# A change to a kernel

A Trainium2 kernel in raw Bass for eight cores. Each change is traced through the code before it is run; then its result is given, and at the end why.

## The inputs

From the reference program:

~~~python
kernel_name = 'mk_vit_tower_d1_tok_img1024_r4_29ede4'
~~~

The reference program's inputs, by name, type and shape, before any split over the cores:

~~~text
x: float32 [32, 3, 256, 256]
L0_tok_scharr: float32 [2, 1, 3, 3]
L0_attn_Wq: float32 [256, 1024]
L0_attn_Wk: float32 [256, 1024]
L0_attn_Wv: float32 [256, 1024]
L0_attn_W_pre_th: float32 [16, 16]
L0_attn_W_post_th: float32 [16, 16]
L0_attn_mem_k: float32 [16, 4, 64]
L0_attn_mem_v: float32 [16, 4, 64]
L0_attn_head_scale_params: float32 [1, 16, 1, 1]
L0_attn_Wg: float32 [256, 1024]
L0_attn_bg: float32 [1024]
L0_attn_Wo: float32 [1024, 256]
L0_ffn_w1: float32 [256, 1024]
L0_ffn_b1: float32 [1024]
L0_ffn_w2: float32 [1024, 256]
L0_ffn_b2: float32 [256]
~~~

## The kernel

This version passes the check below. Parts that the changes do not touch are left out, as marked.

~~~python
from contextlib import ExitStack
import concourse.bass as bass
from concourse import mybir
F32 = mybir.dt.float32
ALU = mybir.AluOpType
ACT = mybir.ActivationFunctionType
AXIS = mybir.AxisListType
P = 128
GRAY = (0.2989, 0.587, 0.114)
LN_EPS = 1e-5
NORM_EPS = 1e-12
QK_SCALE = 10.0
TOPK = 64
MASKED = -1e30
AHEAD = 2
WARM_UP = 10
TAKEN = -3e38
FIRST_SCHEDULE = {
    0: (("cur", "softmax"), ("first", "first_k", 1, 0), ("first", "first_sum_q", 1), ("first", "first_k", 1, 1),
        ("first", "first_turn_q", 1)),
    1: (("cur", "softmax"), ("first", "first_sum_k", 1), ("first", "dots1", 0, 4), ("first", "first_turn_k", 1),
        ("first", "dots1", 4, 6)),
    2: (("cur", "softmax"), ("first", "dots1", 6, 16)),
    3: (("cur", "softmax"), ("first", "weights", 0), ("first", "first_k_rows", 1)),
    4: (("cur", "softmax"), ("next", "load_x"), ("cur", "v", 0, 1)),
    5: (("cur", "softmax"), ("cur", "keep_h"), ("cur", "gate", 0, 1), ("cur", "v", 1, 3)),
    6: (("next", "gray"), ("cur", "softmax")),
    7: (("cur", "gate", 1, 2), ("cur", "softmax"), ("cur", "v", 3, 5), ("cur", "gate", 2, 3),
        ("next", "edges", 0, 1), ("cur", "gate", 3, 4)),
    8: (("cur", "softmax"), ("next", "edges", 1, 2), ("next", "moments"), ("next", "norm1"), ("next", "xn_t")),
    9: (("cur", "softmax"), ("next", "q", 0, 2)),
    10: (("cur", "softmax"), ("next", "q", 2, 4), ("next", "k", 0, 1)),
    11: (("next", "sum_q"), ("cur", "softmax"), ("next", "k", 1, 2), ("next", "turn_q"), ("next", "k", 2, 4),
        ("next", "root_q", 1, 2), ("next", "root_q", 0, 1), ("next", "sum_k")),
    12: (("next", "turn_k"), ("next", "root_k", 0, 2), ("cur", "softmax"), ("next", "dots1", 0, 12), ("next", "k_rows"),
        ("next", "dots1", 12, 16)),
    13: (("next", "dots0", 0, 2), ("cur", "softmax"), ("next", "dots0", 2, 4), ("first", "scale_wo", 0),
        ("next", "dots0", 4, 8)),
    14: (("cur", "softmax"),),
    15: (("cur", "softmax"),),
}
SCHEDULE = {
    0: (("prev", "values", 0, 3), ("cur", "softmax"), ("prev", "values", 3, 4), ("prev", "gate_heads", 0, 3),
        ("prev", "move_h"), ("prev", "gate_heads", 3, 4), ("next", "load_x"), ("cur", "v", 0, 1), ("next", "gray")),
    1: (("cur", "v", 1, 4), ("cur", "softmax"), ("cur", "keep_h")),
    2: (("cur", "softmax"), ("cur", "v", 4, 5), ("next", "edges", 0, 1)),
    3: (("cur", "softmax"), ("next", "edges", 1, 2)),
    4: (("cur", "gate", 0, 1), ("cur", "softmax"), ("next", "moments"), ("cur", "gate", 1, 2), ("next", "norm1"),
        ("cur", "gate", 2, 4), ("next", "xn_t")),
    5: (("cur", "softmax"),),
    6: (("prev", "project"), ("cur", "softmax")),
    7: (("cur", "softmax"), ("next", "q", 0, 1)),
    8: (("prev", "add_project"), ("next", "q", 1, 3), ("cur", "softmax"), ("prev", "norm2"), ("next", "q", 3, 4)),
    9: (("cur", "softmax"), ("next", "k", 0, 1), ("next", "sum_q")),
    10: (("next", "turn_q"), ("next", "root_q", 1, 2), ("next", "root_q", 0, 1), ("cur", "softmax"), ("next", "k", 1, 4)),
    11: (("cur", "softmax"), ("next", "sum_k"), ("prev", "xn2_t"), ("next", "turn_k"), ("next", "root_k", 0, 1)),
    12: (("cur", "softmax"), ("prev", "add_b2"), ("prev", "ffn_up", 0, 1), ("next", "dots1", 0, 8),
        ("next", "root_k", 1, 2), ("next", "dots1", 8, 16)),
    13: (("cur", "softmax"), ("next", "k_rows"), ("next", "dots0", 0, 4), ("prev", "ffn_up", 1, 2),
        ("next", "dots0", 4, 8)),
    14: (("cur", "softmax"), ("prev", "ffn_up", 2, 4)),
    15: (("prev", "ffn_down", 0, 2), ("cur", "softmax"), ("prev", "add_output")),
}
LAST_SCHEDULE = {
    0: (("prev", "values", 0, 1), ("prev", "gate_heads", 0, 1), ("prev", "values", 1, 2),
        ("prev", "gate_heads", 1, 2), ("cur", "softmax"), ("prev", "values", 2, 4), ("cur", "v", 0, 1)),
    1: (("prev", "gate_heads", 2, 3), ("cur", "softmax")),
    2: (("cur", "softmax"), ("prev", "move_h"), ("prev", "gate_heads", 3, 4)),
    3: (("cur", "keep_h"), ("cur", "gate", 0, 1), ("cur", "softmax")),
    4: (("cur", "softmax"), ("cur", "gate", 1, 2), ("cur", "v", 1, 2), ("cur", "gate", 2, 3), ("cur", "v", 2, 4)),
    5: (("cur", "softmax"),),
    6: (("cur", "softmax"), ("prev", "project")),
    7: (("prev", "add_project"), ("cur", "softmax")),
    8: (("cur", "v", 4, 5), ("cur", "softmax")),
    9: (("cur", "softmax"),),
    10: (("cur", "softmax"), ("prev", "norm2")),
    11: (("cur", "gate", 3, 4), ("own", "own_values", 0), ("prev", "xn2_t"), ("prev", "add_b2"), ("cur", "softmax")),
    12: (("cur", "softmax"), ("own", "own_project", 0)),
    13: (("own", "own_norm", 0), ("cur", "softmax"), ("prev", "ffn_up", 0, 4), ("prev", "ffn_down", 0, 1)),
    14: (("cur", "softmax"), ("prev", "ffn_down", 1, 2), ("own", "own_xn_t", 0), ("prev", "add_output"),
        ("own", "own_b2", 0)),
    15: (("own", "own_up", 0), ("own", "own_down", 0), ("cur", "softmax")),
}
OWN_STEPS = ("own_values", "own_project", "own_norm", "own_xn_t", "own_b2", "own_up", "own_down")
FIRST_STEPS = (("first_edges", 0), ("first_moments", 0), ("first_norm", 0), ("first_edges", 1), ("first_xn_t", 0),
               ("first_moments", 1), ("first_q", 0, 0), ("first_q", 0, 1), ("first_norm", 1), ("first_k", 0, 0),
               ("first_sum_q", 0), ("first_k", 0, 1), ("mem_k", 0), ("first_turn_q", 0), ("first_xn_t", 1),
               ("first_sum_k", 0), ("first_q", 1, 0), ("first_turn_k", 0), ("dots0", 0, 8), ("first_k_rows", 0),
               ("first_q", 1, 1))
class Tally:
    def __init__(self, eng):
        self.eng, self.seen = eng, {}
    def __call__(self, sem, events=1):
        self.seen[sem.name] = (sem, self.seen.get(sem.name, (sem, 0))[1] + events)
        return self.seen[sem.name][1]
    def peek(self, sem, events=1):
        return self.seen.get(sem.name, (sem, 0))[1] + events
def vit_layer(nc, x, scharr, Wq, Wk, Wv, W_pre, W_post, mem_k, mem_v, head_scale, Wg, bg, Wo, w1, b1, w2, b2, out):
    B, C, N, D = x.shape
    H, MEM, DH = mem_k.shape
    HD = H * DH
    KT = D // P
    TT = N // P
    FT = HD // P
    WF = w1.shape[1] // P
    J = MEM + N
    R = P // H
    NB = N // R
    NP = NB // 2
    J0 = MEM + P
    I1 = P - R
    REST = J - 2 * P
    assert H * R == P and TT == 2 and KT == 2 and 2 * DH == P and WF == FT == 8 and 0 < REST <= R
    def cols(b):
        return MEM + R * (b + 1)
    ORDER = [p for n in range(NP // 2) for p in (NP - 1 - n, n)]
    LAST_ORDER = ORDER[:5] + [6, 4, 7, 2, 5, 3, 9, 11, 8, 10, 12]
    assert NP == 16 and sorted(LAST_ORDER) == sorted(ORDER)
    FIRST_ORDER = [2, 6, 4, 3, 0, 5, 1, 15, 13, 14, 11, 12, 9, 10, 8, 7]
    assert sorted(FIRST_ORDER) == sorted(ORDER) and FIRST_ORDER[-1] == ORDER[-1] and LAST_ORDER[:AHEAD + 2] == ORDER[:AHEAD + 2]
    def later(s, n, order):
        return ((s + n) % NP, order if s + n < NP else ORDER)
    def before(s, order):
        return (s - 1, order) if s else (NP - 1, ORDER)
    def new_tile(s, order):
        return all((p < NP // 2) != (order[s] < NP // 2) for p in order[:s])
    def score_parts(p):
        n = cols(2 * p + 1)
        return [(0, (0, 1), n)] if 2 * n <= 512 else [(0, (0,), n - R), (n - R, (1,), n)]
    def negated(p):
        return any(plan(2 * p + k)[0] == "low" for k in range(2))
    def plan(b):
        n = cols(b)
        if n <= TOPK:
            return "all", 0, 0
        drop = n - TOPK
        low = drop // 8 + 1
        return ("low", low, drop % 8) if low < 8 else ("top", TOPK // 8, 7)
    with ExitStack() as ctx:
        def sb(name, shape):
            return ctx.enter_context(nc.sbuf_tensor(name, shape, F32))
        def sem(name):
            return ctx.enter_context(nc.semaphore(name))
# ... lines 144 to 166 left out
        xn_t = sb("xn_t", [P, KT, J])
        xn2_t = sb("xn2_t", [P, KT, N])
        out_sb = xn2_t
        q_t = sb("q_t", [P, FT, N])
        k_t = sb("k_t", [P, FT, J])
        v_sb = sb("v_sb", [P, 2, HD])
        gate_t = sb("gate_t", [P, FT, N])
        wide = sb("wide", [P, FT, N])
        dots0 = sb("dots0", [P, H, J0])
        dots1 = sb("dots1", [P, H, J])
        by_row = sb("by_row", [P, 2, 2, J])
        scores = sb("scores", [P, 4, 2, J])
# ... lines 179 to 187 left out
        shift = sb("shift", [P, 2, TT])
        root_q = sb("root_q", [P, TT, H])
        root_k = sb("root_k", [P, TT, H])
        k_rows = sb("k_rows", [P, N])
        top8 = sb("top8", [P, 2, 2, 8])
        cut8 = sb("cut8", [P, 2, 2, 8])
# ... lines 194 to 203 left out
        sum_rows = {"q": x_in[:, 1, 0], "k": x_in[:, 1, 1]}
        mix_in = dots1[:, 7, 0:2 * H].rearrange("p (n h) -> p n h", h=H)
        head_scale_in = xn2_t[:, 0, 0:FT]
        head_scale_all = xn2_t[:, 0, H:2 * H]
        bias_in = dots1[0:2 * FT, 4, 0:P]
        gray_w = dots1[:, 8, 0:1]
        roots = {"q": root_q, "k": root_k}
        v_rest = edge_hi[0:REST, :]
        pt_rest = edge_lo[0:REST].rearrange("p a b c -> p (a b c)")[:, 0:H * R].rearrange("p (h r) -> p h r", h=H)
        banks = [ctx.enter_context(nc.psum_tensor(f"bank{i}", [P, 512], F32)) for i in range(4)]
        score_ps = [ctx.enter_context(nc.psum_tensor(f"score_ps{i}", [P, 512], F32)) for i in range(2)]
        pt_ps = [ctx.enter_context(nc.psum_tensor(f"pt_ps{i}", [P, 512], F32)) for i in range(2)]
# ... lines 216 to 272 left out
        out_stored = sem("out_stored")
        by_row_here = [sem(f"by_row_here{i}") for i in range(2)]
        by_row_scaled = [sem(f"by_row_scaled{i}") for i in range(2)]
        by_row_free = [sem(f"by_row_free{i}") for i in range(2)]
# ... lines 277 to 287 left out
        ONE_BANK = ("project", "xn_t", "xn2_t", "sum_q", "sum_k", "turn_q", "turn_k", "k_rows", "own_project", "own_xn_t", "own_down")
        TWO_BANKS = ("first_edges", "own_values", "own_up")
        CHUNKS = ("values", "v", "gate", "edges", "q", "k", "dots1", "dots0", "ffn_up")
        HALF_BANK = ("first_q", "first_k")
        TILE_BANK = ("mem_k", "first_xn_t", "first_sum_q", "first_sum_k", "first_turn_q", "first_turn_k", "first_k_rows")
        def units(whose, step, *part):
            if step in ONE_BANK or step == "ffn_down" and part[0] == 0:
                return [step]
            if step in TWO_BANKS:
                return [f"{step}.{n}" if whose == "own" else f"{step}.{part[0]}.{n}" for n in range(2)]
            if step in TILE_BANK:
                return [f"{step}.{part[0]}"]
            if step in HALF_BANK:
                return [f"{step}.{part[0]}.{part[1]}"]
            return [f"{'first_' if whose == 'first' else ''}{step}.{n}" for n in range(*part)] if step in CHUNKS else []
        def rotate(steps, among=(0, 1, 2, 3)):
            names = [u for step in steps for u in units(*step)]
            return {u: among[n % len(among)] for n, u in enumerate(names)}
        def slots(schedule):
            return [step for s in range(NP) for step in schedule[s]]
        FILL = [("first", *step) for step in FIRST_STEPS]
        TAIL = [("own", step, 1) for step in OWN_STEPS]
        BANK = {}
        def bank(u):
            return banks[BANK[u]]
        def run(prologue, background, core, after=None):
            def steps(todo, i):
                for whose, step, *part in todo:
                    background(step, None if whose == "first" else i, *part)
            def batch(first, last, i):
                order, schedule = (FIRST_ORDER, FIRST_SCHEDULE) if first else (LAST_ORDER, LAST_SCHEDULE) if last else (ORDER, SCHEDULE)
                BANK.update(rotate(slots(schedule)))
                for s in range(NP):
                    core(s, order, first, last)
                    steps(schedule[s], i)
            BANK.update(rotate(FILL))
            prologue()
            steps(FILL, None)
            core(None, FIRST_ORDER, True, False)
            batch(True, False, 0)
            for i in range(1, B - 1):
# ... lines 329 to 333 left out
        def hurried(step, t):
            return step == "first_norm" or step == "own_norm" and t == TT - 1
        def load_halo(eng, image):
            for dx in range(3):
                lo, hi = max(0, 1 - dx), min(D, D + 1 - dx)
                eng.dma_start(halo[dx:dx + 3 * C - 2:3, :, lo:hi], image[:, P - 1:P + 1, lo + dx - 1:hi + dx - 1]
                              ).then_inc(halo_here, 16)
        @block.sync
        def _(sp):
            tally = Tally(sp)
            def prologue():
                for r in range(2):
                    sp.sem_inc(by_row_free[r], 1)
                with nc.allow_non_contiguous_dma(reason="weights of a few hundred words, once"):
                    sp.dma_start(dots1[:, 3, 0:18],
                                   scharr.rearrange("a b c d -> (a b c d)").partition_broadcast(P)).then_inc(loaded_filters, 16)
                    sp.wait_ge(zeroed, tally(zeroed))
# ... lines 351 to 372 left out
            def regroup(s, order):
                r = s % 2
                p = order[s]
                if new_tile(s, order):
                    sp.wait_ge(dots_ready, tally(dots_ready))
                sp.wait_ge(by_row_free[r], tally(by_row_free[r]))
                n = cols(2 * p + 1)
                for k in range(2):
                    b = 2 * p + k
                    src = dots0 if b < NB // 2 else dots1
                    i0 = R * (b % (NB // 2))
                    sp.dma_start(by_row[:, r, k, 0:n], src[i0:i0 + R, :, 0:n]).then_inc(by_row_here[r], 16)
            def background(step, i, lo=0, hi=1):
                if step == "load_x":
                    sp.wait_ge(halo_free, tally(halo_free))
                    load_halo(sp, x[i + 1])
                if step == "own_down":
                    sp.wait_ge(out_ready, tally(out_ready))
                    sp.dma_start(out[i, P * lo:P * lo + P], h_new[:, lo]).then_inc(out_stored, 16)
                if step == "add_output":
                    sp.wait_ge(out_ready, tally(out_ready))
                    sp.dma_start(out[i - 1].rearrange("(t p) d -> p t d", p=P), out_sb[:]).then_inc(out_stored, 16)
            def core(s, order, first, last):
                if s is None:
                    for n in range(AHEAD + 2):
                        regroup(n, order)
                elif s + AHEAD + 2 < NP or not last:
                    regroup(*later(s, AHEAD + 2, order))
            run(prologue, background, core)
        @block.gpsimd
        def _(pool):
            tally = Tally(pool)
            def chain(ins):
                ins.then_inc(pool_step, 1)
                pool.wait_ge(pool_step, tally(pool_step))
            def make_gray():
                pool.wait_ge(x_here, tally(x_here, 16))
                inner = gray[:, :, 1:D + 1]
                chain(pool.tensor_scalar(inner, x_in[:, 0], GRAY[0], 1.0, ALU.mult, ALU.mult))
                for c in (1, 2):
                    chain(pool.tensor_scalar(x_in[:, c], x_in[:, c], GRAY[c], 1.0, ALU.mult, ALU.mult))
                    chain(pool.tensor_tensor(inner, inner, x_in[:, c], ALU.add))
                pool.sem_inc(gray_ready, 1)
                pool.sem_inc(x_used, 1)
# ... lines 417 to 469 left out
            def normalise_prepare(w, t0=0, t1=TT):
                pool.wait_ge(mv_ready, tally(mv_ready, t1 - t0))
                rs, sh = rstd[:, w, t0:t1], shift[:, w, t0:t1]
                chain(pool.tensor_scalar(rs, mv[:, w, t0:t1, 1], LN_EPS, 1.0, ALU.add, ALU.mult))
                chain(pool.tensor_tensor(rs, rs, power[:].to_broadcast([P, t1 - t0]), ALU.pow))
                chain(pool.tensor_tensor(sh, mv[:, w, t0:t1, 0], rs, ALU.mult))
                chain(pool.tensor_scalar(sh, sh, -1.0, 1.0, ALU.mult, ALU.mult))
                pool.sem_inc(rstd_ready, 1)
            def inverse_root(norms):
                chain(pool.tensor_scalar(norms, norms, NORM_EPS * NORM_EPS, 1.0, ALU.max, ALU.mult))
                chain(pool.tensor_tensor(norms, norms, power[:].to_broadcast([P, H]), ALU.pow))
            def spread_root(t):
                inverse_root(root_k[:, t])
                chain(pool.tensor_scalar(k_spread[:, t].rearrange("p (r h) -> p r h", h=H),
                                         root_k[:, t].unsqueeze(1).to_broadcast([P, R, H]), 1.0, 1.0, ALU.mult, ALU.mult))
            def mask_future(s, order):
                pool.wait_ge(scores_copied, tally(scores_copied))
                for k in range(2):
                    n = cols(2 * order[s] + k)
                    own = scores[:, s % 4, k, n - R:n]
                    pool.tensor_tensor(own, own, future[:], ALU.subtract if negated(order[s]) else ALU.add).then_inc(scores_ready, 1)
            def scale_rows(s, order):
                r = s % 2
                n = cols(2 * order[s] + 1)
                if s == 0 or order is FIRST_ORDER and new_tile(s, order):
                    pool.wait_ge(k_rows_ready, tally(k_rows_ready))
                pool.wait_ge(by_row_here[r], tally(by_row_here[r], 32))
                keys = by_row[:, r, :, MEM:n]
                ins = pool.tensor_tensor(keys, keys, k_rows[:, 0:n - MEM].unsqueeze(1).to_broadcast([P, 2, n - MEM]), ALU.mult)
# ... lines 499 to 504 left out
            def core(s, order, first, last):
                if s is None:
                    scale_rows(0, order)
                    for n in range(AHEAD):
                        scale_rows(n + 1, order)
                        mask_future(n, order)
                    return
                if s + AHEAD < NP or not last:
                    mask_future(*later(s, AHEAD, order))
                if s + AHEAD + 1 < NP or not last:
                    scale_rows(*later(s, AHEAD + 1, order))
# ... lines 516 to 576 left out
        def _(pe):
            tally = Tally(pe)
            holder = {}
            def take_bank(u):
                holder[BANK[u]] = u
                pe.wait_ge(bank_free[BANK[u]], tally(bank_free[BANK[u]]))
                return bank(u)
            def copied(u):
                if holder[BANK[u]] == u:
                    pe.wait_ge(bank_free[BANK[u]], tally.peek(bank_free[BANK[u]]))
            def prologue():
                for k in range(2):
                    pe.sem_inc(score_free[k], 1)
                    pe.sem_inc(pt_free[k], 1)
                for i in range(4):
                    pe.sem_inc(bank_free[i], 1)
                pe.wait_ge(warm_ready, tally(warm_ready))
                for n in range(WARM_UP):
                    pe.matmul(score_ps[0][:, 0:D], warm[:, 0:P], warm, start=True, stop=True)
            def constants():
                pe.wait_ge(const_pe, tally(const_pe))
                ps = take_bank("mem_k.0")
                pe.transpose(ps[:, H * MEM:H * MEM + 2 * FT], bias_in, ident[0:2 * FT, 0:2 * FT])
                pe.transpose(ps[:, 0:H * MEM], dots0[0:H * MEM, 0, 0:P], ident[0:H * MEM, 0:H * MEM]
                             ).then_inc(pe_act[BANK["mem_k.0"]], 1)
            def score_products(s, order):
                r = s % 2
                p = order[s]
                pe.wait_ge(by_row_scaled[r], tally(by_row_scaled[r]))
                pe.wait_ge(score_free[r], tally(score_free[r]))
                for at, ks, n in score_parts(p):
                    mm = pe.matmul(score_ps[r][:, at:at + len(ks) * n], pre_mix[:], by_row[:, r, ks[0]:ks[-1] + 1, 0:n],
                                   start=True, stop=True)
                mm.then_inc(score_full[r], 1)
            def post_products(s, order):
                for k in range(2):
                    b = 2 * order[s] + k
                    n = cols(b)
                    pe.wait_ge(mix_ready, tally(mix_ready))
                    pe.wait_ge(pt_free[k], tally(pt_free[k]))
                    tiles = [(j, min(j + P, n)) for j in range(0, n, P)]
                    for t, (j0, j1) in enumerate(tiles):
                        last_mm = pe.matmul(pt_ps[k][0:j1 - j0, P * t:P * t + P], probs[:, s % 2, k, j0:j1], mix_n[:, s % 2, k, :],
                                            start=True, stop=True)
                    last_mm.then_inc(pt_full[k], 1)
            def core(s, order, first, last):
                if s is None:
                    for n in range(AHEAD):
                        score_products(n, order)
                    return
                if not (s == 0 and first):
                    post_products(*before(s, order))
                if s + AHEAD < NP or not last:
                    score_products(*later(s, AHEAD, order))
# ... lines 631 to 645 left out
            def project():
                for g in range(FT // 2):
                    copied(f"values.{g}")
                ps = take_bank("project")
                for t in range(TT):
                    for f in range(FT):
                        mm = pe.matmul(ps[:, D * t:D * t + D], heads_t[:, f, P * t:P * t + P], wo_sb[:, f, :],
                                       start=(f == 0), stop=(f == FT - 1))
                mm.then_inc(pe_dve[BANK["project"]], 1)
            def features(name, w, src, lo, hi):
                for u in range(lo, hi):
                    ps = take_bank(f"{name}.{u}")
                    for e in range(2):
                        f = 2 * u + e
                        for c in range(KT):
                            mm = pe.matmul(ps[:, N * e:N * e + N], w[:, c, P * f:P * f + P], src[:, c],
                                           start=(c == 0), stop=(c == KT - 1))
                    mm.then_inc(pe_act[BANK[f"{name}.{u}"]], 1)
            def sums_of_squares(u, of, t0, t1):
                ps = take_bank(u)
                toks = slice(P * t0, P * t1)
                for half in range(2):
                    sel = head_sel[:, 2 - 2 * half:34 - 2 * half]
                    for g in range(4):
                        mm = pe.matmul(ps[32 * g:32 * g + 32, toks], sel, squares[of][:, 4 * half + g, toks],
                                       start=(half == 0), stop=(half == 1))
                mm.then_inc(pe_act[BANK[u]], 1)
            def turn_sums(u, of, t0, t1):
                pe.wait_ge(sum_rows_ready, tally(sum_rows_ready))
                ps = take_bank(u)
                for t in range(t0, t1):
                    mm = pe.transpose(ps[:, P * t:P * t + P], sum_rows[of][:, P * t:P * t + P], ident[:])
                mm.then_inc(pe_act[BANK[u]], 1)
            def transposes(u, dst_act):
                ps = take_bank(u)
                for c in range(KT):
                    for t in range(TT):
                        mm = pe.transpose(ps[:, N * c + P * t:N * c + P * t + P], xn[:, t, P * c:P * c + P], ident[:])
                mm.then_inc(dst_act[BANK[u]], 1)
            def dots(name, t, heads, n):
                ps = take_bank(name)
                for at, h in enumerate(heads):
                    rows = slice(DH * (h % 2), DH * (h % 2) + DH)
                    mm = pe.matmul(ps[:, n * at:n * at + n], q_t[rows, h // 2, P * t:P * t + P], k_t[rows, h // 2, 0:n],
                                   start=True, stop=True)
                mm.then_inc(pe_act[BANK[name]], 1)
# ... lines 692 to 710 left out
            def own_product(u, src, w, t, before_it):
                ps = take_bank(u)
                for f in range(FT):
                    if f % (FT // 2) == 0:
                        copied(f"{before_it}.{2 * f // FT}")
                    mm = pe.matmul(ps[:, 0:D], src[:, f, P * t:P * t + P], w[:, f, :], start=(f == 0), stop=(f == FT - 1))
                mm.then_inc(pe_dve[BANK[u]], 1)
            def background(step, i, lo=0, hi=1):
# ... lines 719 to 722 left out
                if step in ("own_xn_t", "first_xn_t"):
                    here = xn_ready if step == "own_xn_t" and lo == 0 else xn_tile
                    pe.wait_ge(here, tally(here))
                    u = f"{step}.{lo}" if step == "first_xn_t" else step
# ... lines 727 to 741 left out
                if step == "own_down":
                    own_product(step, q_t, w2_sb, lo, "own_up")
                if step == "dots1":
                    for h in range(lo, hi):
                        copied(f"first_k.1.{h // 8}" if i is None else f"k.{h // 4}")
                        dots(f"first_dots1.{h}" if i is None else f"dots1.{h}", 1, [h], J)
                if step == "values":
                    values(lo, hi)
# ... lines 750 to 766 left out
                if step == "gate":
                    features("gate", wg_sb, xn_t[:, :, MEM:J], lo, hi)
                if step == "xn2_t":
                    pe.wait_ge(xn_ready, tally(xn_ready, 2))
                    transposes("xn2_t", pe_act)
                if step == "edges":
                    if lo == 0:
                        pe.wait_ge(gray_ready, tally(gray_ready))
                        pe.wait_ge(halo_here, tally(halo_here, 16 * 3))
                    for k in range(lo, hi):
# ... lines 777 to 782 left out
                        mm.then_inc(pe_act[BANK[f"edges.{k}"]], 1)
                if step == "ffn_up":
                    if lo == 0:
                        copied("xn2_t")
                    features("ffn_up", w1_sb, xn2_t, lo, hi)
                if step == "xn_t":
                    pe.wait_ge(xn_ready, tally(xn_ready, 2))
                    transposes("xn_t", pe_act)
                if step == "ffn_down":
                    if lo == 0:
                        for u in range(WF // 2):
                            copied(f"ffn_up.{u}")
                        take_bank("ffn_down")
                    ps = bank("ffn_down")
# ... lines 797 to 806 left out
                if step == "k":
                    features("k", wk_sb, xn_t[:, :, MEM:J], lo, hi)
                if step in ("sum_q", "sum_k"):
                    for n in range(FT // 2):
                        copied(f"{step[-1]}.{n}")
                    sums_of_squares(step, step[-1], 0, TT)
                if step in ("turn_q", "turn_k"):
                    turn_sums(step, step[-1], 0, TT)
                if step == "mem_k":
# ... lines 816 to 818 left out
                if step == "first_edges":
                    pe.wait_ge(gray_ready, tally(gray_ready))
                    for k in range(2):
# ... lines 822 to 825 left out
                        for dx in range(3):
                            pe.matmul(ps[:, 0:D], bands[:, k, dx, :], gray[:, lo, dx:dx + D], start=(dx == 0), stop=False)
                        if lo == 0 and k == 0:
                            pe.wait_ge(halo_w_ready, tally(halo_w_ready))
                            pe.wait_ge(halo_here, tally(halo_here, 16 * 3))
# ... lines 831 to 850 left out
                if step == "first_k_rows":
                    pe.wait_ge(k_root_ready, tally(k_root_ready))
                    u = f"{step}.{lo}"
                    pe.transpose(take_bank(u)[:, 0:P], k_spread[:, lo, :], ident[:]).then_inc(pe_act[BANK[u]], 1)
                if step == "k_rows":
                    pe.wait_ge(k_root_ready, tally(k_root_ready))
                    ps = take_bank(step)
                    for t in range(TT):
                        mm = pe.transpose(ps[:, P * t:P * t + P], k_spread[:, t, :], ident[:])
                    mm.then_inc(pe_act[BANK[step]], 1)
                if step == "dots0":
                    for u in range(lo, hi):
                        copied(f"first_k.0.{u // 4}" if i is None else f"k.{u // 2}")
                        h = 4 * (u // 2) + u % 2
                        dots(f"first_dots0.{u}" if i is None else f"dots0.{u}", 0, [h, h + 2], J0)
            run(prologue, background, core, lambda: post_products(NP - 1, LAST_ORDER))
        @block.scalar
        def _(act):
            tally = Tally(act)
            at = {}
            def full(u):
                act.wait_ge(pe_act[BANK[u]], tally(pe_act[BANK[u]]))
                return bank(u)
            def both(ins, u, ready):
                ins.then_inc(act_step, 1)
                act.wait_ge(act_step, tally(act_step))
                act.sem_inc(bank_free[BANK[u]], 1)
                act.sem_inc(ready, 1)
            def free(ins, u):
                ins.then_inc(bank_free[BANK[u]], 1)
            def halves(ps):
                return ps[:].rearrange("p (e n) -> p e n", e=2)
            def prologue():
                act.sem_inc(scores_free, 4)
                act.sem_inc(out_stored, 16)
                for t in range(TT):
                    act.dma_start(x_in[:, :, t], x[0, :, P * t:P * t + P].rearrange("c p d -> p c d")).then_inc(first_x_here[t], 16)
                act.dma_start(wq_sb[:], Wq.rearrange("(k p) n -> p k n", p=P)).then_inc(loaded_wq, 16)
                act.dma_start(wk_sb[:], Wk.rearrange("(k p) n -> p k n", p=P)).then_inc(loaded_wk, 16)
                act.wait_ge(table_ready, tally(table_ready))
                act.activation(table_warm[:], table_warm[:], ACT.Exp)
            def constants():
                act.wait_ge(const_act, tally(const_act))
                ps = full("mem_k.0")
                act.mul(half_bg[:], ps[:, H * MEM:H * MEM + FT], 0.5)
                act.copy(b1_sb[:], ps[:, H * MEM + FT:H * MEM + 2 * FT])
                for e in range(2):
                    rows = slice(DH * e, DH * e + DH)
                    src = ps[rows, 0:H * MEM].rearrange("p (f e m) -> p f e m", e=2, m=MEM)[:, :, e, :]
                    ins = act.copy(k_t[rows, :, 0:MEM], src)
                free(ins, "mem_k.0")
# ... lines 902 to 914 left out
            def exponentials(s, order):
                act.wait_ge(max_ready, tally(max_ready, 2))
                if plan(2 * order[s])[0] == "top":
                    act.mul(neg_max[:, s % 2, :], top8[:, s % 2, :, 0], -1.0).then_inc(act_step, 1)
                    act.wait_ge(act_step, tally(act_step))
                for k in range(2):
                    b = 2 * order[s] + k
                    n = cols(b)
                    kind = plan(b)[0]
                    act.activation(probs[:, s % 2, k, 0:n], scores[:, s % 4, k, 0:n], ACT.Exp,
                                   bias=neg_max[:, s % 2, k:k + 1], scale=-1.0 if negated(order[s]) else 1.0,
                                   accum_out=total[:, s % 2, k:k + 1] if kind == "all" else None).then_inc(exp_ready, 1)
            def normalise_mix(s, order):
                act.wait_ge(inv_ready, tally(inv_ready))
                for k in range(2):
                    act.mul(mix_n[:, s % 2, k, :], post_mix[:], inv_total[:, s % 2, k:k + 1]).then_inc(mix_ready, 1)
            def copy_probs(s, order):
                for k in range(2):
                    b = 2 * order[s] + k
                    n = cols(b)
                    act.wait_ge(pt_full[k], tally(pt_full[k]))
                    for t, j0 in enumerate(range(0, n, P)):
                        m = min(P, n - j0)
                        src = pt_ps[k][0:m, P * t:P * t + P].rearrange("p (r h) -> p h r", h=H)
                        dst = (pt0[0:m, :, R * b:R * b + R], pt1[0:m, :, R * b - I1:R * b - I1 + R] if b >= NB // 2 - 1 else None,
                               pt_rest)[t]
                        ins = act.copy(dst, src)
                    ins.then_inc(pt_free[k], 1)
            def core(s, order, first, last):
                if s is None:
                    for n in range(AHEAD):
                        copy_scores(n, order)
                    exponentials(0, order)
                    return
                if not (s == 0 and first):
                    copy_probs(*before(s, order))
                if s + AHEAD < NP or not last:
                    copy_scores(*later(s, AHEAD, order))
                at["slot"], at["order"], at["more"] = s, order, s + 1 < NP or not last
            def normalise(w, src):
                act.wait_ge(rstd_ready, tally(rstd_ready))
                for t in range(TT):
                    act.activation(xn[:, t], src[:, t], ACT.Identity, bias=shift[:, w, t:t + 1], scale=rstd[:, w, t:t + 1]
                                   ).then_inc(xn_ready, 1)
            def background(step, i, lo=0, hi=1):
                if step == "own_norm" and lo == 0:
                    act.wait_ge(rstd_ready, tally(rstd_ready))
                    act.activation(xn[:, lo], h_new[:, lo], ACT.Identity, bias=shift[:, 0, lo:lo + 1], scale=rstd[:, 0, lo:lo + 1]
# ... lines 963 to 968 left out
                        ins = act.activation(dst[:, lo], full(u)[:, 0:D], ACT.Abs, scale=0.5)
                        both(ins, u, first_abs) if k == 1 else free(ins, u)
                    if lo == TT - 1:
                        act.sem_inc(halo_free, 1)
                if step == "first_xn_t":
                    u = f"{step}.{lo}"
                    free(act.copy(xn_t[:, :, MEM + P * lo:MEM + P * lo + P], full(u)[:, 0:KT * P].rearrange("p (c n) -> p c n", c=KT)), u)
                if step in ("first_q", "first_k"):
                    toks = slice(P * lo, P * lo + P)
                    fs = slice(FT // 2 * hi, FT // 2 * (hi + 1))
                    dst = q_t if step == "first_q" else k_t[:, :, MEM:J]
                    u = f"{step}.{lo}.{hi}"
                    ps = full(u)[:].rearrange("p (f n) -> p f n", n=P)
                    act.copy(dst[:, fs, toks], ps)
                    free(act.activation(squares[step[-1]][:, fs, toks], ps, ACT.Square), u)
                if step in ("first_sum_q", "first_sum_k"):
                    u = f"{step}.{lo}"
                    toks = slice(P * lo, P * lo + P)
                    both(act.copy(sum_rows[step[-1]][:, toks], full(u)[:, toks]), u, sum_rows_ready)
                if step in ("first_turn_q", "first_turn_k"):
                    u = f"{step}.{lo}"
                    src = full(u)[:, P * lo:P * lo + P].rearrange("p (g m) -> p g m", g=4)[:, :, 0:4]
                    both(act.copy(roots[step[-1]][:, lo].rearrange("p (a g e) -> p g a e", a=2, g=4),
                                  src.rearrange("p g (a e) -> p g a e", a=2)), u, sums_ready)
                if step == "first_k_rows":
                    u = f"{step}.{lo}"
                    both(act.copy(k_rows[:, P * lo:P * lo + P], full(u)[:, 0:P]), u, k_rows_ready)
                if step == "own_xn_t":
                    ps = full(step)
                    both(act.copy(xn_t[:, :, P * lo:P * lo + P], ps[:, 0:KT * P].rearrange("p (c n) -> p c n", c=KT)), step, xn2_done)
                if step == "own_up":
                    u = "own_up.0"
                    ps = full(u)
                    for f in range(WF // 2):
                        ins = act.activation(q_t[:, f, P * lo:P * lo + P], ps[:, P * f:P * f + P], ACT.Relu, bias=b1_sb[:, f:f + 1])
                    free(ins, u)
                if step == "load_x":
                    act.wait_ge(x_used, tally(x_used))
                    act.dma_start(x_in[:], x[i + 1].rearrange("c (t p) d -> p c t d", p=P)).then_inc(x_here, 16)
                if step == "softmax":
                    normalise_mix(at["slot"], at["order"])
                    if at["more"]:
                        exponentials(*later(at["slot"], 1, at["order"]))
                if step in ("dots1", "dots0") and lo == 0:
                    act.wait_ge(q_root_ready, tally(q_root_ready))
                if step == "dots1":
                    for h in range(lo, hi):
                        u = f"first_dots1.{h}" if i is None else f"dots1.{h}"
                        ps = full(u)
                        ins = act.mul(dots1[:, h, :], ps[:, 0:J], root_q[:, 1, h:h + 1])
                        both(ins, u, dots_ready) if h == H - 1 else free(ins, u)
                if step == "dots0":
                    for n in range(lo, hi):
                        u = f"first_dots0.{n}" if i is None else f"dots0.{n}"
                        ps = full(u)
                        h = 4 * (n // 2) + n % 2
                        for e in range(2):
                            ins = act.mul(dots0[:, h + 2 * e, :], ps[:, J0 * e:J0 * e + J0], root_q[:, 0, h + 2 * e:h + 2 * e + 1])
                        both(ins, u, dots_ready) if n == 7 else free(ins, u)
                if step == "k_rows":
                    ps = full(step)
                    act.wait_ge(k_rows_free, tally(k_rows_free))
                    both(act.copy(k_rows[:], ps[:, 0:N]), step, k_rows_ready)
                if step == "v":
                    for n in range(lo, hi):
                        u = f"v.{n}"
                        ps = full(u)
                        jt, half = divmod(n, 2)
                        if n == 4:
                            for g in range(4):
                                ins = act.copy(v_rest[:, HD // 4 * g:HD // 4 * (g + 1)], ps[32 * g:32 * g + REST, 0:HD // 4])
                            free(ins, u)
                            continue
                        ins = act.copy(v_sb[:, jt, 512 * half:512 * half + 512], ps[:])
                        if n != 1:
                            free(ins, u)
                            continue
                        ins.then_inc(act_step, 1)
                        act.wait_ge(act_step, tally(act_step))
                        act.sem_inc(bank_free[BANK[u]], 1)
                        act.dma_start(v_sb[0:MEM, 0, :].rearrange("m (h d) -> m h d", h=H),
                                      mem_v.rearrange("h m d -> m h d")).then_inc(mem_v_here, 16)
                if step == "gate":
                    for n in range(lo, hi):
                        u = f"gate.{n}"
                        ps = full(u)
                        for e in range(2):
                            f = 2 * n + e
                            ins = act.activation(gate_t[:, f, :], ps[:, N * e:N * e + N], ACT.Tanh,
                                                 bias=half_bg[:, f:f + 1], scale=0.5)
                        both(ins, u, gates_ready) if n == FT // 2 - 1 else free(ins, u)
                if step == "norm2":
                    normalise(1, h_mid)
                if step == "xn2_t":
                    u = "xn2_t"
                    ps = full(u)
                    act.wait_ge(out_stored, tally(out_stored, 16))
                    both(act.copy(xn2_t[:], halves(ps)), u, xn2_done)
                if step == "edges":
                    if lo == 0:
# ... lines 1069 to 1074 left out
                    if hi == 2:
                        act.sem_inc(halo_free, 1)
                if step == "ffn_up":
                    for n in range(lo, hi):
                        u = f"ffn_up.{n}"
                        ps = full(u)
                        for e in range(2):
# ... lines 1082 to 1088 left out
                if step in ("q", "k"):
                    dst = q_t if step == "q" else k_t[:, :, MEM:J]
                    for n in range(lo, hi):
# ... lines 1092 to 1094 left out
                        free(act.activation(squares[step][:, 2 * n:2 * n + 2], halves(ps), ACT.Square), u)
                if step in ("sum_q", "sum_k"):
                    ps = full(step)
                    both(act.copy(sum_rows[step[-1]], ps[:, 0:N]), step, sum_rows_ready)
                if step in ("turn_q", "turn_k"):
                    ps = full(step)
                    for t in range(TT):
# ... lines 1102 to 1104 left out
                    both(ins, step, sums_ready)
            run(prologue, background, core, lambda: copy_probs(NP - 1, LAST_ORDER))
            act.wait_ge(out_stored, tally(out_stored, 16 * (1 + TT)))
        @block.vector
        def _(dve):
            tally = Tally(dve)
            def full(u):
                dve.wait_ge(pe_dve[BANK[u]], tally(pe_dve[BANK[u]]))
                return bank(u)
            def make_first_gray(t):
                dve.wait_ge(first_x_here[t], tally(first_x_here[t], 16))
                inner = gray[:, t, 1:D + 1]
                dve.tensor_scalar(inner, x_in[:, 0, t], GRAY[0], None, ALU.mult).then_inc(dve_step, 1)
                for c in (1, 2):
                    dve.wait_ge(dve_step, tally(dve_step))
                    dve.scalar_tensor_tensor(out=inner, in0=x_in[:, c, t], scalar=GRAY[c], in1=inner, op0=ALU.mult, op1=ALU.add
                                             ).then_inc(dve_step, 1)
                dve.wait_ge(dve_step, tally(dve_step))
                dve.sem_inc(gray_ready, 1)
            def prologue():
                dve.wait_ge(loaded_filters, tally(loaded_filters, 16))
                dve.wait_ge(taps_ready, tally(taps_ready))
                for k in range(2):
                    for dy in range(3):
                        for dx in range(3):
                            tap = dots1[:, 3, 9 * k + 3 * dy + dx:9 * k + 3 * dy + dx + 1]
                            band = bands[:, k, dx, :]
                            if dy == 0:
                                ins = dve.tensor_scalar(band, dots1[:, dy, 0:P], tap, None, ALU.mult)
                            else:
                                ins = dve.scalar_tensor_tensor(out=band, in0=dots1[:, dy, 0:P], scalar=tap, in1=band,
                                                               op0=ALU.mult, op1=ALU.add)
                            ins.then_inc(dve_step, 1)
# ... lines 1138 to 1148 left out
            def memory_norms():
                dve.wait_ge(const_dve, tally(const_dve))
                mem = slice(0, H * MEM)
                dve.scalar_tensor_tensor(out=dots0[mem, 1, 0:DH], in0=dots1[mem, 5, 0:DH], scalar=1.0,
                                         in1=dots1[mem, 5, 0:DH], op0=ALU.mult, op1=ALU.mult,
                                         accum_out=total[mem, 0, 0:1]).then_inc(mv_ready, 1)
            def views(s, order):
                p = order[s]
                return ([plan(2 * p + k) for k in range(2)],
                        [scores[:, s % 4, k, 0:cols(2 * p + k)] for k in range(2)],
                        [work[:, k, 0:cols(2 * p + k)] for k in range(2)])
            def find_max(s, order):
                plans, src, _ = views(s, order)
                dve.wait_ge(scores_ready, tally(scores_ready, 2))
                for k in range(2):
                    if plans[k][0] == "top":
                        dve.max(top8[:, s % 2, k, :], src[k]).then_inc(max_step[k], 1)
                    elif negated(order[s]):
                        dve.tensor_reduce(neg_max[:, s % 2, k:k + 1], src[k], AXIS.X, ALU.min).then_inc(max_ready, 1)
                    else:
                        dve.tensor_reduce(neg_max[:, s % 2, k:k + 1], src[k], AXIS.X, ALU.max, negate=True).then_inc(max_ready, 1)
            def give_max(s, order):
                for k, (kind, _, _) in enumerate(views(s, order)[0]):
                    if kind == "top":
                        dve.wait_ge(max_step[k], tally(max_step[k]))
                        dve.sem_inc(max_ready, 1)
            def start_cut(s, order):
                plans, src, wrk = views(s, order)
                for k in range(2):
                    if plans[k][0] == "low":
                        dve.max(cut8[:, s % 2, k, :], src[k]).then_inc(block_step[k], 1)
                    elif plans[k][0] == "top":
                        dve.match_replace(wrk[k], top8[:, s % 2, k, :], src[k], TAKEN).then_inc(block_step[k], 1)
            def find_cut(s, order):
                plans, src, wrk = views(s, order)
                for r in range(1, 8):
                    for k in range(2):
                        if r < plans[k][1] and not (r == 1 and plans[k][0] == "top"):
                            dve.wait_ge(block_step[k], tally(block_step[k]))
                            dve.match_replace(wrk[k], cut8[:, s % 2, k, :], src[k] if r == 1 else wrk[k], TAKEN
                                              ).then_inc(block_step[k], 1)
                    for k in range(2):
                        if r < plans[k][1]:
                            dve.wait_ge(block_step[k], tally(block_step[k]))
                            dve.max(cut8[:, s % 2, k, :], wrk[k]).then_inc(block_step[k], 1)
# ... lines 1194 to 1206 left out
            def give_inverse(s, order):
                summed = [k for k in range(2) if plan(2 * order[s] + k)[0] != "all"]
                if summed:
                    dve.wait_ge(sum_step, tally(sum_step, len(summed)))
                dve.reciprocal(inv_total[:, s % 2, :], total[:, s % 2, :]).then_inc(inv_ready, 1)
                dve.sem_inc(scores_free, 1)
            def core(s, order, first, last):
                new = (0, order) if s is None else later(s, 1, order)
                more = s is None or s + 1 < NP or not last
                if more:
                    find_max(*new)
                if s is not None:
                    cut_and_sum(s, order)
                if more:
                    give_max(*new)
                    start_cut(*new)
                if s is not None:
                    give_inverse(s, order)
                if more:
                    find_cut(*new)
            def moments(w, src):
                for t in range(TT):
                    dve.bn_stats(stats[:, t, :], src[:, t]).then_inc(dve_step, 1)
                for t in range(TT):
                    dve.wait_ge(dve_step, tally(dve_step))
                    dve.bn_aggr(mv[:, w, t, :], stats[:, t, :]).then_inc(mv_ready, 1)
            def gate_heads(lo, hi):
                for g in range(lo, hi):
                    u = f"values.{g}"
                    ps = full(u)
                    fs = slice(2 * g, 2 * g + 2)
                    if g == 0:
                        dve.wait_ge(gates_ready, tally(gates_ready))
                    dve.scalar_tensor_tensor(out=heads_t[:, fs, :], in0=gate_t[:, fs, :], scalar=1.0,
                                             in1=ps[:].rearrange("p (f n) -> p f n", n=N), op0=ALU.add, op1=ALU.mult
                                             ).then_inc(bank_free[BANK[u]], 1)
            def background(step, i, lo=0, hi=1):
# ... lines 1244 to 1248 left out
                if step == "own_values":
                    for n in range(2):
                        u = f"own_values.{n}"
                        ps = full(u)
                        fs = slice(FT // 2 * n, FT // 2 * (n + 1))
                        if lo == 0 and n == 0:
                            dve.wait_ge(gates_ready, tally(gates_ready))
                        dve.scalar_tensor_tensor(out=heads_t[:, fs, own], in0=gate_t[:, fs, own], scalar=1.0,
# ... lines 1257 to 1314 left out
CORES = 8
_INS = ["x", "L0_tok_scharr", "L0_attn_Wq", "L0_attn_Wk", "L0_attn_Wv", "L0_attn_W_pre_th", "L0_attn_W_post_th", "L0_attn_mem_k",
        "L0_attn_mem_v", "L0_attn_head_scale_params", "L0_attn_Wg", "L0_attn_bg", "L0_attn_Wo", "L0_ffn_w1", "L0_ffn_b1",
        "L0_ffn_w2", "L0_ffn_b2"]
def kernel(**inputs):
# ... lines 1320 to 1328 left out
    for name in _INS:
        a = _np.asarray(inputs[name])
        if name in ("L0_attn_W_pre_th", "L0_attn_W_post_th"):
            a = _np.tile(a.T, (P // a.shape[0], 1))
# ... lines 1333 to 1335 left out
        args.append(nc.dram_tensor(f"in_{name}_dram", shape, _mybir.dt.from_np(a.dtype), kind="ExternalInput").ap())
    out = nc.dram_tensor("out_dram", (share, rows, width), _mybir.dt.float32, kind="ExternalOutput").ap()
# ... lines 1338 to 1343 left out
~~~

## The check

Each version is built for the chip and then run in the instruction-level simulator with its race detector on. The run must end, and the outputs must be finite and agree with the reference within bounds. A version can fail by a data race, a semaphore race, a deadlock, NaN or inf, wrong values, a read of memory that it has not written, or a refusal by the build. The simulator fills memory that was never written with NaN and refuses most reads of bytes that still belong to an earlier tile. The race detector takes semaphore waits and drains, with what follows from them, as order. Queue order serves between TensorE's matmuls and transposes, except in the row-tile case below; on another engine it does not order a compute instruction's write after an earlier compute instruction's read, whatever the distance. It also counts as data races, when nothing orders them, two engines on one PSUM bank and 32-partition quadrant, reads included; two matmuls from different row tiles of one tiling mode into one bank and quadrant; and two Pool instructions in which different Q7 cores both read or both write the same 16 partitions, the cores being counted from each operand's start partition. A wait on an engine's compute instruction covers its earlier compute instructions. Most reads of SBUF or PSUM bytes last written under another tensor's name are refused, padding included.

## Change 1, to the kernel above

~~~diff
--- before.py
+++ after.py
@@ -52,13 +52,14 @@
     7: (("cur", "softmax"), ("next", "q", 0, 1)),
     8: (("prev", "add_project"), ("next", "q", 1, 3), ("cur", "softmax"), ("prev", "norm2"), ("next", "q", 3, 4)),
     9: (("cur", "softmax"), ("next", "k", 0, 1), ("next", "sum_q")),
-    10: (("next", "turn_q"), ("next", "root_q", 1, 2), ("next", "root_q", 0, 1), ("cur", "softmax"), ("next", "k", 1, 4)),
-    11: (("cur", "softmax"), ("next", "sum_k"), ("prev", "xn2_t"), ("next", "turn_k"), ("next", "root_k", 0, 1)),
-    12: (("cur", "softmax"), ("prev", "add_b2"), ("prev", "ffn_up", 0, 1), ("next", "dots1", 0, 8),
-        ("next", "root_k", 1, 2), ("next", "dots1", 8, 16)),
-    13: (("cur", "softmax"), ("next", "k_rows"), ("next", "dots0", 0, 4), ("prev", "ffn_up", 1, 2),
-        ("next", "dots0", 4, 8)),
-    14: (("cur", "softmax"), ("prev", "ffn_up", 2, 4)),
+    10: (("next", "turn_q"), ("next", "root_q", 1, 2), ("next", "root_q", 0, 1), ("cur", "softmax"), ("next", "k", 1, 3)),
+    11: (("cur", "softmax"), ("next", "dots1", 0, 4), ("next", "k", 3, 4), ("prev", "xn2_t"), ("next", "dots1", 4, 8),
+        ("next", "sum_k")),
+    12: (("prev", "add_b2"), ("cur", "softmax"), ("next", "turn_k"), ("next", "root_k", 0, 1), ("prev", "ffn_up", 0, 1),
+        ("next", "dots1", 8, 12), ("next", "root_k", 1, 2), ("prev", "ffn_up", 1, 2), ("next", "dots1", 12, 16)),
+    13: (("cur", "softmax"), ("next", "dots0", 0, 2), ("next", "k_rows"), ("prev", "ffn_up", 2, 3),
+        ("next", "dots0", 2, 6), ("prev", "ffn_up", 3, 4), ("next", "dots0", 6, 8)),
+    14: (("cur", "softmax"),),
     15: (("prev", "ffn_down", 0, 2), ("cur", "softmax"), ("prev", "add_output")),
 }
 LAST_SCHEDULE = {
~~~

### Trace

1. The diff has one hunk, inside `SCHEDULE` (the middle images).
 - Slot 10: `k` 1..4 becomes 1..3 (writes `k_t`, `squares["k"]`).
 - Slot 11: `dots1` 0..4, `k` 3..4, `xn2_t`, `dots1` 4..8, `sum_k` follow the softmax. `turn_k` and `root_k` 0 leave. This touches the `dots1` buffer, `k_t`, `xn2_t`, `sum_rows["k"]`.
 - Slot 12: `add_b2` goes ahead of the softmax. Then come `turn_k`, `root_k` 0, `ffn_up` 0, `dots1` 8..12, `root_k` 1, `ffn_up` 1, `dots1` 12..16.
 - Slot 13: `dots0` in pieces 0..2, 2..6, 6..8, with `k_rows`, `ffn_up` 2 and `ffn_up` 3 between.
 - Slot 14: `ffn_up` leaves.
 - `rotate(slots(schedule))` renumbers the four `banks`, and with them `pe_act`, `pe_dve`, `bank_free`.

2. Slot 10/11, operands of `dots1`. Does head 0..3 have its `k_t` when `k.3` does not yet exist? `features` packs f = 2u and 2u+1, and heads h and h+1 share f = h//2, so unit `k.0` holds heads 0..3, `k.1` heads 4..7, `k.3` heads 12..15. PE calls `copied(f"k.{h // 4}")`: heads 0..3 wait on `k.0` (slot 9), heads 4..7 on `k.1` (slot 10), heads 12..15 on `k.3`, now issued in slot 11 ahead of them. If the bank has since been taken by another unit, `take_bank` already waited for its release. The scale `root_q` is covered by ACT's `act.wait_ge(q_root_ready, ...)` at lo == 0, and `root_q` is issued in slot 10. Closed.

3. Is the step-specific wait repeated? `if step in ("dots1", "dots0") and lo == 0` fires once for `dots1` 0..4 and once for `dots0` 0..2, as often as with the old pieces. The increments of `dots_ready` fire at h == H-1 and n == 7, each once per image. Counts hold.

4. Slot 11, destination of `dots1`. `act.mul(dots1[:, h, :], ...)` overwrites the current image's products. Who still reads them? `regroup` on SP reads `src[i0:i0 + R, :, 0:n]` with src = `dots1` for b >= NB//2 = 16, that is p >= 8. `ORDER` is 15, 0, 14, 1, 13, 2, 12, 3, 11, 4, 10, 5, 9, 6, 8, 7. The last position with p >= 8 is s = 14 (p = 8, b = 16 and 17). SP core(s) regroups s + AHEAD + 2 = s + 4, so s = 14 is regrouped in slot 10. Its two DMAs read `dots1` partitions 0..15 and 16..31, all heads, into `by_row[:, 0]`, and increment `by_row_here[0]`.

5. What tells another engine that these DMAs have finished? `by_row_here[0]` is awaited in Pool's `scale_rows(14)`, called from Pool core(11) as `later(s, AHEAD + 1)`. From there `by_row_scaled[0]` goes to PE `score_products(14)`, called in core(12), then `score_full[0]` to ACT's `copy_scores(14)`, called in core(12). In the old schedule `dots1` 0..8 stood in slot 12, after ACT's core(12), so this chain came before its write.

6. Now the first `dots1` write is in ACT's slot 11. What has ACT taken by then? In core(11) it calls `copy_scores(13)`, whose scores come from the `by_row` half r = 1, a different semaphore and DMA. The softmax of slot 11 runs `normalise_mix(11)`, awaiting `inv_ready` for s = 11, and `exponentials(12)`, awaiting `max_ready` for s = 12. DVE gives the latter after `scores_ready` from `mask_future(12)`, which Pool issued in core(10). None of these follow `scale_rows(14)`.

7. Could the PE side supply the order? `dots` waits in `copied`, `take_bank`, then increments `pe_act`. PE's latest foreground step is `score_products(13)` in core(11), which waits `by_row_scaled[1]` for s = 13, raised for `scale_rows(13)` in Pool core(10). `scale_rows(14)` comes later on Pool. The other Pool signal, `q_root_ready`, comes from slot 10's `root_q` steps, ahead of Pool's core(11).

8. Could DMA completion for s = 14 be implied by that for s = 13? `by_row_here[1]` belongs to an earlier-issued regroup, and an earlier completion says nothing about a later DMA. The Trainium skill's DMA page says only the full completion increment means that the data has moved. SP's own issue of s = 14 also waits on `by_row_free[0]`, which is upstream of the DMA and gives ACT no order. The lines of `copy_scores` and part of `scale_rows` are left out. Yet for s = 13 they have no printed reason to touch `by_row_here` of s = 14.

9. So ACT's `act.mul(dots1[:, 0, :], ...)` for the next image writes partitions 0..127, including 0..31, against an unordered SP DMA read of the same bytes. The same holds for heads 1..7, including those after `xn2_t`, whose only ACT waits are its own bank and `out_stored`. Heads 8..15 in slot 12 are after `copy_scores(14)` and are ordered.

10. Slot 12. `turn_k` waits `sum_rows_ready` from slot 11's `sum_k`, whose `copied` calls cover `k.0..k.3`. `root_k` 0 then 1 precede `k_rows` in slot 13 and its `k_root_ready` wait. `add_b2` is a partly unseen background step; what it awaits comes from `xn2_t` and earlier. `ffn_up` 0 still follows `xn2_t` with `copied("xn2_t")`.

11. Slot 13. Is `dots0` early too? Its last reader is s = 15 (p = 7), regrouped in slot 11, and ACT's `copy_scores(15)` is in core(13), before slot 13's `dots0`. Ordered. Pool's `scale_rows` for the next s = 0 in core(13) waits `k_rows_ready`; PE and ACT produce it in slot 13, their softmax needing only `mask_future(14)` from Pool core(12). No cycle appears. `ffn_up` 3 still precedes `ffn_down` in slot 15.

12. Weighing: banks, counts and the wait graph hold, but `dots1` 0..8 moved one slot ahead of the chain that proved the s = 14 regroup had read `dots1`. The missing order exists on every schedule, and the race detector judges order rather than luck of timing. The middle loop `for i in range(1, B - 1)` must run for it to show, which the share per core (left out) decides. The forecast is a data race between ACT's `dots1` write and SP's regroup DMA.

Verdict before the run: it fails with a data race (chance of passing: 10 in 100).

### Result

The version failed with a data race.

~~~text
RaceCondition: Single-core race (core 0)
WRITE(dots1) without proper synchronization with prior op READ(dots1) that updates by_row_here0 to 496, but this WRITE only waited on by_row_here0 >= 480. The prior op is SDMA packets on HWDGE queue of SP (qSPDynamicHW) engines 0,1,2,3,4,5,6,7 (#87 on engine 0).
Prior Instruction I-180 :  SP DMACopy wait:S[by_row_free0]>=16 out=[dt.float32@by_row_set:[[1040, 128], [1, 1], [1, 148]]] in=[dt.float32@dots1_set:[[4160, 8], [260, 16], [1, 148]]] queue=qSPDynamicHW mode=Copy oob_is_err=True cce_op=AluOpType.bypass single_packet=False ant_dge_precooked=False  update:S[by_row_here0]+=16
Current Instruction I-4084 : ACT Activation wait:S[bank2_full_for_act]>=30 out=[dt.float32@dots1_set:[[4160, 128], [1, 260]]] in=[dt.float32@bank2_set:[[512, 128], [1, 260]], 0, dt.float32@root_q_set+16:[[32, 128], [1, 1]], 0] func=ActivationFunctionType.Identity  update:S[bank2_free]++1
~~~

## Trying a fix

Steps 5 to 9 found this: I-180 is the s = 14 regroup, p = 8, 148 columns, raising by_row_here0 to 496; I-4084 inherits only 480. Moving both root_q steps behind Pool's scale_rows(14) lets ACT's existing q_root_ready wait supply order.

~~~diff
--- before.py
+++ after.py
@@ -53,6 +53,7 @@
     8: (("prev", "add_project"), ("next", "q", 1, 3), ("cur", "softmax"), ("prev", "norm2"), ("next", "q", 3, 4)),
     9: (("cur", "softmax"), ("next", "k", 0, 1), ("next", "sum_q")),
-    10: (("next", "turn_q"), ("next", "root_q", 1, 2), ("next", "root_q", 0, 1), ("cur", "softmax"), ("next", "k", 1, 3)),
-    11: (("cur", "softmax"), ("next", "dots1", 0, 4), ("next", "k", 3, 4), ("prev", "xn2_t"), ("next", "dots1", 4, 8),
+    10: (("next", "turn_q"), ("cur", "softmax"), ("next", "k", 1, 3)),
+    11: (("next", "root_q", 1, 2), ("next", "root_q", 0, 1), ("cur", "softmax"), ("next", "dots1", 0, 4),
+        ("next", "k", 3, 4), ("prev", "xn2_t"), ("next", "dots1", 4, 8),
         ("next", "sum_k")),
     12: (("prev", "add_b2"), ("cur", "softmax"), ("next", "turn_k"), ("next", "root_k", 0, 1), ("prev", "ffn_up", 0, 1),
~~~

Pool's core(11) waits for both s = 14 DMAs in scale_rows(14) before root_q likely raises q_root_ready. ACT waits on that before dots1 head 0, so all slot 11 writes follow the reads. The root_q order and counts stay the same. Pool's core(11) needs copy_scores(13), which ACT issues earlier, so no cycle appears. The remaining risk is a left-out root_q line or a second race hidden by the first. Chance of passing: 82 in 100.

The patched version passed the check.

The pass confirms that the moved `root_q` steps supply the missing order; that Pool raises `q_root_ready` there rests on left-out lines, as the forecast's "likely" says (not run on a chip). It cures the fault and keeps the early `dots1` heads. It gives up running `root_q` ahead of `scale_rows(14)`. Putting `dots1` 0..8 back in slot 12 should also mend it (not run), at the cost of that part of the change.

## Why change 1 failed

The deciding rule, printed with the check, is that semaphore waits, and what follows from them, give order; the Trainium skill's DMA page says that only the full completion increment means the data has landed. Before the change, `copy_scores(14)` in ACT's `core(12)` came ahead of the first `dots1` write and was likely the link (its lines are left out). A chip could be harmed too: the copy may pick up the next image's products (not run).

The trace in hindsight. Steps 4 to 9 decided it, with the true cause. Steps 5 and 8 rested partly on the left-out lines of `copy_scores` and `scale_rows`; the counts in the message settle it for the changed version, where the write had waited only for 480, and they also show that the middle loop of step 12 runs. Step 7 was right that `q_root_ready` came too early from slot 10; the patched version moves that signal behind Pool's `core(11)`.

False details:
- Step 4, "partitions 0..15 and 16..31": R = 128/16 = 8, so 0..7 and 8..15; the message prints 8 partitions. Step 9's "including 0..31" should be 0..15.
- Step 9, "only ACT waits are its own bank and `out_stored`": `both` also waits `act_step`.
- Step 11, "needing only `mask_future(14)`": `normalise_mix(13)` also waits `inv_ready`.

To carry over. When a schedule change moves a compute producer of the next image earlier, find every DMA that may still be reading the old buffer and check that, by its new slot, the completion of each follows from what the writing engine has waited for or drained, directly or through a chain.
